# A change to a kernel

A Trainium2 kernel in raw Bass. Each change is traced through the code before it is run; then its result is given, and at the end why.

## The inputs

From the reference program:

~~~python
kernel_name = 'mk_perceiver_d1_seqx_r2_65d88d'
~~~

The reference program's inputs, by name, type and shape:

~~~text
x: float32 [1, 512, 512]
ctx_1024: float32 [1, 8192, 512]
L0_xattn_Wq: float32 [512, 1024]
L0_xattn_bq: float32 [1024]
L0_xattn_Wk: float32 [512, 1024]
L0_xattn_bk: float32 [1024]
L0_xattn_Wv: float32 [512, 1024]
L0_xattn_bv: float32 [1024]
L0_xattn_Wo: float32 [1024, 512]
L0_xattn_bo: float32 [512]
L0_attn_norm1_w: float32 [512]
L0_attn_norm2_w: float32 [512]
L0_attn_in_proj_w: float32 [2048, 512]
L0_attn_conv_w: float32 [1024, 1, 4]
L0_attn_conv_b: float32 [1024]
L0_attn_x_proj_w: float32 [64, 1024]
L0_attn_dt_proj_w: float32 [1024, 32]
L0_attn_dt_proj_b: float32 [1024]
L0_attn_A_log: float32 [1024, 16]
L0_attn_D: float32 [1024]
L0_attn_out_proj_w: float32 [512, 1024]
L0_attn_w1: float32 [2048, 512]
L0_attn_w3: float32 [2048, 512]
L0_attn_w2: float32 [512, 2048]
L0_ffn_router_w: float32 [16, 512]
L0_ffn_gate_up_w: float32 [16, 512, 1024]
L0_ffn_down_w: float32 [16, 512, 512]
L0_ffn_shared_gate_w: float32 [1024, 512]
L0_ffn_shared_up_w: float32 [1024, 512]
L0_ffn_shared_down_w: float32 [512, 1024]
~~~

## The kernel

This version passes the check below. Parts that the changes do not touch are left out, as marked.

~~~python
import math
import numpy as np
import concourse.bass as bass
from concourse import mybir
from contextlib import ExitStack
F32 = mybir.dt.float32
F16 = mybir.dt.float16
ALU = mybir.AluOpType
ACT = mybir.ActivationFunctionType
AX = mybir.AxisListType
P = 128
T = 512
D = 512
TT = T // P
DC = D // P
SA = 16.0
SW = 256.0
class Chain:
    def __init__(self, eng, sem):
        self.eng, self.sem, self.n = eng, sem, 0
    def inc(self, ins):
        self.n += 1
        return ins.then_inc(self.sem, 1)
    def wait(self):
        self.eng.wait_ge(self.sem, self.n)
    def done(self, ins):
        self.inc(ins)
# ... lines 28 to 36 left out
    def sb(self, name, shape, dt=F32):
        return self.ctx.enter_context(self.nc.sbuf_tensor(f"{self.prefix}_{name}", shape, dt))
    def ps(self, name, shape, dt=F32):
        return self.ctx.enter_context(self.nc.psum_tensor(f"{self.prefix}_{name}", shape, dt))
    def sem(self, name):
        self.sems.append(self.nc.alloc_semaphore(f"{self.prefix}_{name}"))
        return self.sems[-1]
def identity(nc, pool, tile, made):
    nc.gpsimd.memset(tile[:, :], 0.0).then_inc(made, 1)
    pool.wait_ge(made, 1)
    nc.gpsimd.affine_select(out=tile[:, :], in_=tile[:, :], compare_op=ALU.not_equal, fill=1.0,
                            base=0, pattern=[[-1, P]], channel_multiplier=1).then_inc(made, 1)
NH = 16
DH = 64
S = 8192
CK = 512
NCK = S // CK
PAIRS = NH // 2
KT = S // P
WC = 2048
TW = 3
WT = TW * (NCK // 2 - 1)
def latent_queries(nc, keep, x, wq, bq, wk, wv, bk, ctxT, q_dram):
    with ExitStack() as ctx:
        m = Space(nc, ctx, "lq")
        N = NH * DH
        xs = m.sb("xs", [P, TT, D])
        rows = Rows(m)
        xn = m.sb("xn", [P, TT, D])
        xh, xl = (m.sb(n, [P, DC, T], F16) for n in ("xh", "xl"))
        wf = [m.sb(f"wf{i}", [P, DC, N // 2]) for i in range(3)]
# ... lines 68 to 85 stand in the diff
        los = (wl, keep.wkl, keep.wvl)
        @block.sync
        def _(sp):
            sp.dma_start(xs[:, :, :], x.rearrange("(t p) d -> p t d", p=P)).then_inc(x_in, 16)
            for n, (w, cols) in enumerate(halves):
                if n >= 3:
                    sp.wait_ge(wl_ready, n - 2)
                src = (wq, wk, wv)[w].rearrange("(c p) n -> p c n", p=P)
                sp.dma_start(wf[n % 3][:, :, :], src[:, :, cols]).then_inc(w_in[n % 3], 16)
                if n == 1:
                    sp.dma_start(bqc[:, :], bq).then_inc(b_in, 16)
            sp.dma_start(keep.bkc[:, :], bk).then_inc(c_in, 16)
            for n in range(2):
                sp.dma_start(keep.cf[n][:, :, :], ctxT.rearrange("(c p) s -> p c s", p=P)[:, :, n * CK:(n + 1) * CK]
                             ).then_inc(c_in, 16)
            for js in (slice(0, 4), slice(4, 8)):
                sp.wait_ge(ql_ready, js.stop)
                for s, q in enumerate((qh, ql)):
                    sp.dma_start(q_dram[s].rearrange("(j p) t -> p j t", p=P)[:, js, :], q[:, js, :]).then_inc(q_out, 16)
            sp.wait_ge(c_in, 48)
            sp.wait_ge(q_out, 64)
# ... lines 107 to 116 stand in the diff
                w, cols = halves[n]
                act.wait_ge(w_in[n % 3], 16 * (n // 3 + 1))
                nc.scalar.activation(his[w][:, :, cols], wf[n % 3][:, :, :], ACT.Copy, scale=SW).then_inc(wh_ready, 1)
            act.wait_ge(var_ready, 1)
            nc.scalar.activation(rows.sd[:, :], rows.var[:, :], ACT.Sqrt).then_inc(sd_ready, 1)
            split(0)
            for c in range(DC):
                act.wait_ge(xT_ready, c + 1)
                nc.scalar.activation(xh[:, c, :], xT[:, c, :], ACT.Copy, scale=SA).then_inc(xh_ready, 1)
            split(1)
            split(2)
            act.wait_ge(b_ready, 1)
            for j in range(PAIRS):
                act.wait_ge(q_ready, j + 1)
                if j >= 4:
                    act.wait_ge(ql_ready, j - 3)
                nc.scalar.activation(qf[:, j % 4, :], qp[:, j % 4, :], ACT.Identity, bias=bqs[:, j:j + 1],
                                     scale=1.0 / SW).then_inc(qf_ready, 1)
                act.wait_ge(qf_ready, j + 1)
                nc.scalar.activation(qh[:, j, :], qf[:, j % 4, :], ACT.Copy).then_inc(qh_ready, 1)
                if j % 2 and j < 6:
                    split(3 + j // 2)
            act.wait_ge(c_in, 48)
            nc.scalar.activation(keep.ch[0][:, :, :], keep.cf[0][:, :, :], ACT.Copy, scale=SA).then_inc(ch_ready, 1)
        @block.vector
        def _(dve):
            own = Chain(dve, own_dve)
            def split(n):
                w, cols = halves[n]
                dve.wait_ge(wh_ready, n + 1)
                nc.vector.scalar_tensor_tensor(los[w][:, :, cols], wf[n % 3][:, :, :], SW, his[w][:, :, cols],
                                               ALU.mult, ALU.subtract).then_inc(wl_ready, 1)
            dve.wait_ge(x_in, 16)
            row_factor(nc, dve, own, xs, *rows.all, var_ready, sd_ready, 1, 1e-5, False)
            for t in range(TT):
                nc.vector.tensor_scalar(xn[:, t, :], xs[:, t, :], rows.mv[:, t, 0:1], rows.rs[:, t:t + 1],
                                        ALU.subtract, ALU.mult).then_inc(xn_ready, 1)
            dve.wait_ge(b_in, 16)
            nc.vector.tensor_scalar(bqs[:, :], bqc[:, :], SA, None, ALU.mult).then_inc(b_ready, 1)
            split(0)
            for c in range(DC):
                dve.wait_ge(xh_ready, c + 1)
                nc.vector.scalar_tensor_tensor(xl[:, c, :], xT[:, c, :], SA, xh[:, c, :], ALU.mult,
                                               ALU.subtract).then_inc(xl_ready, 1)
# ... lines 161 to 170 stand in the diff
                if j % 2 and j < 6:
                    split(3 + j // 2)
            dve.wait_ge(c_in, 48)
            nc.vector.tensor_scalar(keep.bks[:, :], keep.bkc[:, :], SA, None, ALU.mult)
            dve.wait_ge(ch_ready, 1)
            nc.vector.scalar_tensor_tensor(keep.cl[0][:, :, :], keep.cf[0][:, :, :], SA, keep.ch[0][:, :, :],
                                           ALU.mult, ALU.subtract)
        @block.tensor
        def _(pe):
            pe.wait_ge(made, 2)
            pe.wait_ge(xn_ready, TT)
            transpose_rows(nc, xn, xT, ident, xT_ready)
            pe.wait_ge(xl_ready, DC)
            for j in range(PAIRS):
                if j % 4 == 0:
                    pe.wait_ge(wl_ready, j // 4 + 1)
                if j >= 4:
                    pe.wait_ge(qf_ready, j - 3)
                cols = slice(j * P, (j + 1) * P)
                product(nc, qp[:, j % 4, :], [p for c in range(DC) for p in
                                              three(wh[:, c, cols], wl[:, c, cols], xh[:, c, :], xl[:, c, :])]
                        ).then_inc(q_ready, 1)
LOG_P_MAX = math.log(256.0)
ONE_K = 256.0
SCORE = 1.0 / (SA * SA * 8)
def context_keys_values(nc, keep, ctxT, kd, vd, m_dram, wpack, wsplit):
    with ExitStack() as ctx:
        m = Space(nc, ctx, "kv")
        cf, ch, cl, bks = keep.cf, keep.ch, keep.cl, keep.bks
        kf = m.sb("kf", [P, 4, CK])
        ksh, ksl = ([m.sb(f"{n}{i}", [P, PAIRS, CK], F16) for i in range(2)] for n in ("ksh", "ksl"))
        vs = [m.sb(f"vs{i}", [P, NH, CK // P, 2 * DH], F16) for i in range(2)]
        tf = [m.sb(f"tf{i}", [P, WC]) for i in range(TW)]
        th, tl = ([m.sb(f"{n}{i}", [P, WC], F16) for i in range(TW)] for n in ("th", "tl"))
        mx = m.sb("mx", [P, NCK * NH * TT])
        mr, negm = m.sb("mr", [P, NH * TT]), m.sb("negm", [P, NH * TT])
        mrow = m.sb("mrow", [NH * TT, P], F16)
        ident = m.sb("ident", [P, P])
        kp, vp = m.ps("kp", [P, 2, CK]), m.ps("vp", [P, 2, CK])
# ... lines 210 to 216 stand in the diff
        k_ready, s1_ready = m.sem("k_ready"), m.sem("s1_ready")
        kf_ready, kl_ready, vl_ready, s1_max = m.sem("kf_ready"), m.sem("kl_ready"), m.sem("vl_ready"), m.sem("s1_max")
        tl_ready, v_ready = m.sem("tl_ready"), m.sem("v_ready")
        kh_ready, vh_ready = m.sem("kh_ready"), m.sem("vh_ready")
        k_out = [m.sem(f"k_out{i}") for i in range(2)]
        v_out = [m.sem(f"v_out{i}") for i in range(2)]
        mr_ready, negm_ready, mt_ready, mrow_ready, m_out = (
# ... lines 224 to 230 stand in the diff
            with eng.Fori(0, NCK // 2 - 1) as i:
                for odd in (1, 0):
                    chunk(i * 2 + (2 - odd), odd, i + (1 - odd), i, {2: 0, 6: 1} if odd else {4: 2})
            chunk(NCK - 1, 1, NCK // 2 - 1, None, {})
        @block.sync
        def _(sp):
            with sp.Fori(0, NCK // 2 - 1) as i:
                for odd in (1, 0):
                    sp.wait_ge(ch_ready, i * 2 + (2 - odd))
                    sp.wait_ge(cl_ready, i * 2 + (2 - odd))
                    sp.dma_start(cf[1 - odd][:, :, :],
                                 ctx_v[:, :, bass.ds(i * (2 * CK) + (3 - odd) * CK, CK)]).then_inc(c_in[1 - odd], 16)
                    for e in ((0, 1) if odd else (2,)):
                        sp.wait_ge(tl_ready, i * TW + e + 1)
                        sp.dma_start(tf[e][:, :], wpack[bass.ds(i * TW + e, 1), :, :]
                                     .rearrange("o p n -> (o p) n")).then_inc(t_in[e], 16)
            sp.wait_ge(mrow_ready, 1)
            sp.dma_start(m_dram.rearrange("(r p) -> r p", p=P), mrow[:, :]).then_inc(m_out, 16)
            sp.wait_ge(m_out, 16)
            for e in range(TW):
                sp.wait_ge(t_out[e], 32 * (NCK // 2))
            for par in range(2):
                sp.wait_ge(k_out[par], 64 * (NCK // 2 + 1))
# ... lines 254 to 260 stand in the diff
                act.wait_ge(k_out[par], 64 * (uses + 1))
                act.wait_ge(v_out[par], 16 * (uses + 1))
                for n in range(8):
                    act.wait_ge(k_ready, PAIRS * g + n + 1)
                    act.wait_ge(kl_ready, PAIRS * g + n + 1)
                    nc.scalar.activation(kf[:, n % 4, :], kp[:, n % 2, :], ACT.Identity,
                                         bias=bks[:, n:n + 1], scale=1.0 / SW).then_inc(kf_ready, 1)
                    act.wait_ge(kf_ready, PAIRS * g + n + 1 + 2)
                    nc.scalar.activation(ksh[par][:, n, :], kf[:, n % 4, :], ACT.Copy).then_inc(kh_ready, 1)
                    act.wait_ge(v_ready, VT * g + n + 2)
                    kt, half = n // 2, n % 2
                    nc.scalar.activation(
                        vs[par][:, half * 8:(half + 1) * 8, kt, 0:DH],
                        vp[:, n % 2, :].rearrange("p (h d) -> p h d", d=DH), ACT.Copy,
                        scale=1.0 / SW).then_inc(vh_ready, 1)
                    if n == 0 and (i is not None or g == 0):
                        nxt = 1 - par
                        act.wait_ge(c_in[nxt], 16 * (uses + 1) + 16 * par)
                        nc.scalar.activation(ch[nxt][:, :, :], cf[nxt][:, :, :], ACT.Copy,
                                             scale=SA).then_inc(ch_ready, 1)
                    if n in tiles:
                        e = tiles[n]
                        act.wait_ge(t_in[e], 16 * (i + 1))
                        act.wait_ge(t_out[e], 32 * (i + 1))
                        nc.scalar.activation(th[e][:, :], tf[e][:, :], ACT.Copy, scale=SW).then_inc(th_ready, 1)
                act.wait_ge(kl_ready, PAIRS * (g + 1) + 4)
                for s, ks in enumerate((ksh, ksl)):
                    for hd in range(2):
                        act.dma_start(kd[s].rearrange("d (j e) n -> d j e n", e=2)[:, :, hd, bass.ds(g * CK, CK)],
                                      ks[par][hd * DH:(hd + 1) * DH, :, :]).then_inc(k_out[par], 16)
                act.wait_ge(vl_ready, VT * (g + 1) + 2)
                act.dma_start(vd.rearrange("h p s -> p h s")[:, :, bass.ds(g * CK, CK)],
                              vs[par].rearrange("p h t c -> p h (t c)")).then_inc(v_out[par], 16)
                for e in tiles.values():
                    act.wait_ge(tl_ready, i * TW + e + 1 + TW)
                    for s, t in enumerate((th, tl)):
                        act.dma_start(wsplit[s].rearrange("p w n -> p (w n)")[:, bass.ds(i * (TW * WC) + e * WC, WC)],
                                      t[e][:, :]).then_inc(t_out[e], 16)
            chunks(act, chunk)
            act.wait_ge(mt_ready, 1)
            nc.scalar.activation(mrow[:, :], kp[0:NH * TT, 0, 0:P], ACT.Copy).then_inc(mrow_ready, 1)
        @block.vector
        def _(dve):
            dve.sem_inc(kf_ready, 2)
            dve.sem_inc(kl_ready, 4)
            dve.sem_inc(vl_ready, 2)
            dve.sem_inc(s1_max, 2)
            dve.sem_inc(tl_ready, TW)
            dve.sem_inc(v_ready, 1)
            for par in range(2):
                dve.sem_inc(k_out[par], 64)
                dve.sem_inc(v_out[par], 16)
                dve.sem_inc(c_in[par], 16)
            dve.sem_inc(ch_ready, 1)
# ... lines 315 to 380 stand in the diff
                for n in range(8):
                    pe.wait_ge(kf_ready, PAIRS * g + n + 1)
# ... lines 383 to 404 stand in the diff
RING = 8
LAG = 2
HP = KT // 2
HD = HP // 2
NQ = 4
DVE_HI = (2, 5, 7)
def act_highs(n):
    return n // 8 * (8 - len(DVE_HI)) + sum(k not in DVE_HI for k in range(n % 8))
def attention(nc, keep, q_dram, m_dram, kd, vd, sums):
    with ExitStack() as ctx:
        m = Space(nc, ctx, "at")
        qh = m.sb("qh", [P, NH * T], F16)
        ql = m.sb("ql", [P, NH * T], F16)
        k_cur = m.sb("k_cur", [P, S], F16)
        k_one = m.sb("k_one", [P, S], F16)
        vs = m.sb("vs", [P, KT, P], F16)
        ones = m.sb("ones", [P, 32], F16)
        pf = m.sb("pf", [P, RING, 2, T])
        ph, pl = (m.sb(n, [P, RING, 2, T], F16) for n in ("ph", "pl"))
# ... lines 424 to 436 left out
        def _(sp):
            src = q_dram.rearrange("s (h d) t -> s d h t", d=DH)
            def load_queries(first, end, sem):
                for q, s, at in ((qh, 0, 0), (ql, 1, 0), (qh, 0, DH)):
                    sp.dma_start(q[at:at + DH, first * T:end * T].rearrange("d (h t) -> d h t", t=T),
                                 src[s][:, first:end, :]).then_inc(sem, 16)
            def load_keys(n, q):
                cols = slice(q * QK, (q + 1) * QK)
                for k, s, at in ((k_cur, 0, 0), (k_cur, 1, DH), (k_one, 0, 0)):
                    sp.dma_start(k[at:at + DH, cols],
                                 kd[s].rearrange("d h n -> d (h n)")[:, bass.ds(n * S + q * QK, QK)]).then_inc(k_in[q], 16)
            def load_values(n, q):
                sp.dma_start(vs[:, q * 2 * QP:(q + 1) * 2 * QP, :].rearrange("p k c -> p (k c)"),
                             vd.rearrange("h p s -> p h s")[:, bass.ds(n, 1), q * QK:(q + 1) * QK]
                             .rearrange("p h s -> p (h s)")).then_inc(v_in[q], 16)
            load_queries(0, 1, q_in)
            for q in range(NQ):
                load_keys(0, q)
                if q == 0:
                    sp.wait_ge(ql_zero, 1)
                    sp.dma_start(ql[DH:DH + 1, :], m_dram.rearrange("(o n) -> o n", o=1)).then_inc(q_in, 16)
                load_values(0, q)
            load_queries(1, NH, q_rest_in)
# ... lines 460 to 465 left out
            def store(j, e):
# ... lines 467 to 470 left out
                for n in range(2):
                    sp.dma_start(keep.heads[n].rearrange("p j t -> p (j t)")[e * DH:(e + 1) * DH, bass.ds(j * T, T)],
                                 parts[n * DH:(n + 1) * DH, 0, :]).then_inc(o_out, 16)
# ... lines 474 to 480 left out
            sp.wait_ge(o_out, 48 * NH + 48)
# ... lines 482 to 502 left out
        def _(act):
# ... lines 504 to 508 left out
            def pair(h, s):
# ... lines 510 to 512 left out
                nc.scalar.activation(pf[:, s % RING, :, :], st[:, s % 2, :, :], ACT.Exp,
                                     scale=SCORE).then_inc(pf_ready, 1)
# ... lines 515 to 518 left out
        def _(dve):
            nc.vector.memset(ql[DH:P, :], 0.0).then_inc(ql_zero, 1)
# ... lines 521 to 524 left out
            def pair(h, s):
# ... lines 526 to 533 left out
                nc.vector.tensor_tensor(pl[:, s % RING, :, :], pf[:, s % RING, :, :], ph[:, s % RING, :, :],
                                        ALU.subtract).then_inc(pl_ready, 1)
# ... lines 536 to 542 left out
        def _(pe):
            def values(h, d):
# ... lines 545 to 554 left out
                for s in both:
                    for e in range(2):
                        for c in range(2):
                            to = slice(e * DH + c * 32, e * DH + (c + 1) * 32)
                            nc.tensor.matmul(acc[to, 0, :], vs[:, 2 * s + e, c * 32:(c + 1) * 32],
                                             pl[:, s % RING, e, :], start=False, stop=(s == HP - 1),
                                             tile_position=(0, to.start))
                for s in both:
                    if s == 0:
                        pe.wait_ge(acc_read, h * 2 + 2)
                    for n, (p, half) in enumerate((p, half) for p in (ph, pl) for half in range(2)):
                        last = nc.tensor.matmul(acc[n * 32:(n + 1) * 32, 1, :], ones[:, :], p[:, s % RING, half, :],
                                                start=(s == 0), stop=(s == HP - 1), tile_position=(0, n * 32))
                    last.then_inc(pv_done, 1)
            def scores(h, ahead, w):
                g = (h + ahead) * HP + w
                if ahead and w == 0:
                    pe.wait_ge(q_rest_in, 48)
                if w % QP == 0:
                    pe.wait_ge(k_in[w // QP], 48 * (h + ahead + 1))
                    pe.wait_ge(const_ready, 3 + 2 * (w // QP))
                if not isinstance(g, int) or g >= 2:
                    pe.wait_ge(pf_ready, g - 1)
                q = bass.ds((h + ahead) * T, T)
                for e in range(2):
                    tile = slice((2 * w + e) * P, (2 * w + e + 1) * P)
                    nc.tensor.matmul(st[:, w % 2, e, :], k_cur[:, tile], qh[:, q], start=True, stop=False)
                    last = nc.tensor.matmul(st[:, w % 2, e, :], k_one[:, tile], ql[:, q], start=False, stop=True)
                last.then_inc(st_ready, 1)
# ... lines 584 to 601 left out
def load_split(eng, wsplit, where, hi, lo, sem):
    at, n = where
    for s, t in enumerate((hi, lo)):
        eng.dma_start(t, wsplit[s][:, at:at + n, :].rearrange("p w n -> p (w n)")).then_inc(sem, 16)
UNSCALE = 1.0 / (SA * SW)
def row_factor(nc, dve, own, src, st, mv, var, sd, rs, tmp, var_ready, sd_ready, n, eps, rms):
# ... lines 608 to 613 left out
    if rms:
        own.done(nc.vector.tensor_tensor(tmp[:, :], mv[:, :, 0], mv[:, :, 0], ALU.mult))
        own.done(nc.vector.tensor_tensor(tmp[:, :], tmp[:, :], mv[:, :, 1], ALU.add))
        nc.vector.tensor_scalar(var[:, :], tmp[:, :], eps, None, ALU.add).then_inc(var_ready, 1)
    else:
        nc.vector.tensor_scalar(var[:, :], mv[:, :, 1], eps, None, ALU.add).then_inc(var_ready, 1)
# ... lines 620 to 631 left out
def transpose_rows(nc, src, dst, ident, ready):
    for c in range(DC):
        for t in range(TT):
            last = nc.tensor.transpose(dst[:, c, t * P:(t + 1) * P], src[:, t, c * P:(c + 1) * P], ident[:, :])
        last.then_inc(ready, 1)
def product(nc, out, pairs, start=True, stop=True):
    for n, (a, b) in enumerate(pairs):
        last = nc.tensor.matmul(out, a, b, start=(start and n == 0), stop=(stop and n == len(pairs) - 1))
    return last
def three(ah, al, bh, bl):
    return [(ah, bh), (ah, bl), (al, bh)]
def project_attention(nc, keep, x, sums, r_dram, bv, bo, n1w, wsplit):
    with ExitStack() as ctx:
# ... lines 645 to 652 left out
        rows = Rows(m)
# ... lines 654 to 663 left out
        hT_ready, hh_ready, hl_ready, made = m.sem("hT_ready"), m.sem("hh_ready"), m.sem("hl_ready"), m.sem("made")
        block = ctx.enter_context(nc.Block())
        @block.sync
        def _(sp):
# ... lines 668 to 676 left out
            for n, js in enumerate(r_parts):
                for hd in range(2):
                    src = r_dram.rearrange("(j e t) -> j e t", e=2, t=T)[js, hd, :].partition_broadcast(DH)
                    sp.dma_start(rb[hd * DH:(hd + 1) * DH, js, :], src).then_inc(rb_in[n], 16)
# ... lines 681 to 687 left out
        def _(act):
# ... lines 689 to 692 left out
            for n in range(2):
                act.wait_ge(var_ready, n + 1)
                nc.scalar.activation(rows.sd[:, :], rows.var[:, :], ACT.Sqrt).then_inc(sd_ready, 1)
# ... lines 696 to 699 left out
        def _(dve):
# ... lines 701 to 706 left out
            nc.vector.tensor_scalar(bvs[:, :], bvc[:, :], SA, None, ALU.mult).then_inc(consts, 1)
            nc.vector.tensor_scalar(nws[:, :], nw[:, :], SA, None, ALU.mult).then_inc(consts, 1)
# ... lines 709 to 712 left out
            def low(j):
                dve.wait_ge(oh_ready, j + 1)
                nc.vector.scalar_tensor_tensor(ol[:, j, :], a0[:, j, :], bvs[:, j:j + 1], oh[:, j, :],
                                               ALU.add, ALU.subtract).then_inc(ol_ready, 1)
# ... lines 717 to 742 left out
            for c in range(DC):
                dve.wait_ge(hh_ready, c + 1)
                nc.vector.scalar_tensor_tensor(keep.hl[:, c, :], hT[:, c, :], nws[:, c:c + 1], keep.hh[:, c, :],
                                               ALU.mult, ALU.subtract).then_inc(hl_ready, 1)
        @block.tensor
        def _(pe):
            pe.wait_ge(made, 2)
            pe.wait_ge(w_in, 32)
            for j in range(PAIRS):
                pe.wait_ge(ol_ready, j + 1)
                for t in range(TT):
                    tok = slice(t * P, (t + 1) * P)
                    last = product(nc, yp[:, t, :], three(oh[:, j, tok], ol[:, j, tok], woh[:, j, :], wol[:, j, :]),
# ... lines 756 to 761 left out
DIC = DI // P
DS = 16
DR = 32
HN = 4
PASSES = DS // HN
# ... lines 767 to 769 left out
def mamba_inputs(nc, keep, convw, convb, dtb, xd_dram, wsplit):
    with ExitStack() as ctx:
# ... lines 772 to 779 left out
        ds = m.sb("ds", [3 * DR, T], F16)
# ... lines 781 to 797 left out
        def _(sp):
# ... lines 799 to 802 left out
            for n, s in enumerate((0, 1, 0)):
                at = DIC * 64 + 64
# ... lines 805 to 815 left out
        def _(act):
# ... lines 817 to 823 left out
            after = {c + 1 + c // 2: c for c in range(DIC)}
# ... lines 825 to 850 left out
        def _(dve):
# ... lines 852 to 858 left out
            for f in range(DIC):
# ... lines 860 to 862 left out
                for k in range(1, 4):
                    ins = nc.vector.scalar_tensor_tensor(c, xp[:, f, k:k + T], cw[:, f, k:k + 1], c, ALU.mult, ALU.add)
# ... lines 865 to 883 left out
        def _(pe):
            def x_proj(c):
                pe.wait_ge(xil_ready, c + 1)
                last = product(nc, xdp[:, :], three(xpw[0][:, c, :], xpw[1][:, c, :], xih[:, c, :], xil[:, c, :]),
# ... lines 888 to 911 left out
def mamba_scan(nc, keep, a_log, dskip, xd_dram, wsplit):
    with ExitStack() as ctx:
# ... lines 914 to 926 left out
        in_sem, made, a_ready, zero_ready = m.sem("in_sem"), m.sem("made"), m.sem("a_ready"), m.sem("zero_ready")
        da_ready, scanned, hc_ready, summed = (m.sem(n) for n in ("da_ready", "scanned", "hc_ready", "summed"))
        xk_ready = m.sem("xk_ready")
        c_in = [m.sem(f"c_in{q}") for q in range(PASSES)]
# ... lines 931 to 948 left out
        def _(act):
# ... lines 950 to 956 left out
            for i, (f, q) in enumerate(passes):
# ... lines 958 to 964 left out
                for n in range(HN):
                    s = q * HN + n
                    last = nc.scalar.activation(da[i % 2][:, n, 1:], keep.delta[:, f, 1:], ACT.Exp,
# ... lines 968 to 1013 left out
        def _(pe):
            def out_proj(j):
                pe.wait_ge(yl_ready, j + 1)
                for t in range(TT):
                    tok = slice(t * P, (t + 1) * P)
                    last = product(nc, op[:, t, :], three(keep.yh[:, j, tok], keep.yl[:, j, tok], wh[:, j, :], wl[:, j, :]),
# ... lines 1020 to 1023 left out
            for i, (f, q) in enumerate(passes):
# ... lines 1025 to 1030 left out
                for n in range(HN):
                    last = nc.tensor.matmul(yp[:, f % 2, :], ident[:, :], hs[i % 2][:, n, :],
# ... lines 1033 to 1043 left out
    for n, at in enumerate((W.W1[0], W.W3[0])):
# ... lines 1045 to 1047 left out
def second_norm(nc, keep, n2w, wsplit):
    with ExitStack() as ctx:
        m = Space(nc, ctx, "mo")
        nw, nws, h = m.sb("nw", [P, DC]), m.sb("nws", [P, DC]), m.sb("h", [P, TT, D])
        rows = Rows(m)
        ident = m.sb("ident", [P, P])
        hT = m.ps("hT", [P, DC, T])
        next_in, n_in, own_dve, made = (m.sem(n) for n in ("next_in", "n_in", "own_dve", "made"))
# ... lines 1056 to 1105 left out
def gated_mlp(nc, keep, wsplit, gate_up, down):
    with ExitStack() as ctx:
# ... lines 1108 to 1113 left out
        rows = Rows(m)
# ... lines 1115 to 1131 left out
        def _(act):
# ... lines 1133 to 1143 left out
            nc.scalar.activation(ex.gh[0], ex.gf[0], ACT.Copy, scale=SW).then_inc(next_h, 1)
            act.wait_ge(var_ready, 1)
            nc.scalar.activation(rows.sd[:, :], rows.var[:, :], ACT.Sqrt).then_inc(sd_ready, 1)
        @block.vector
        def _(dve):
            own = Chain(dve, own_dve)
            def low(f):
                dve.wait_ge(mh_ready, f + 1)
                nc.vector.tensor_tensor(ml[:, f, :], mf[:, f % 2, :], mh[:, f, :], ALU.subtract).then_inc(ml_ready, 1)
# ... lines 1153 to 1165 left out
            nc.vector.scalar_tensor_tensor(ex.gl[0], ex.gf[0], SW, ex.gh[0], ALU.mult,
                                           ALU.subtract).then_inc(next_l, 1)
# ... lines 1168 to 1178 left out
        def _(pe):
# ... lines 1180 to 1194 left out
            for t in range(TT):
                tok = slice(t * P, (t + 1) * P)
                for j in range(DFC):
                    if t == 0:
                        pe.wait_ge(ml_ready, j + 1)
                    last = product(nc, op[:, t, :], three(mh[:, j, tok], ml[:, j, tok], w2h[:, j, :], w2l[:, j, :]),
                                   start=(j == 0), stop=(j == DFC - 1))
                last.then_inc(o_ready, 1)
def route(nc, keep, gates, wsplit):
    with ExitStack() as ctx:
# ... lines 1205 to 1212 left out
        w_in, made, rank_ready, own_dve = m.sem("w_in"), m.sem("made"), m.sem("rank_ready"), m.sem("own_dve")
# ... lines 1214 to 1217 left out
        def _(sp):
            at = DIC * 64
            for s, r in enumerate((rh, rl)):
                sp.dma_start(r.rearrange("p c n -> p (c n)"), wsplit[s][:, W.SMALL[0], at:at + DC * NE]).then_inc(w_in, 16)
# ... lines 1222 to 1228 left out
        def _(act):
            for c in range(DC):
                act.wait_ge(hT_ready, c + 1)
                nc.scalar.activation(keep.hh[:, c, :], hT[:, c, :], ACT.Copy, scale=SA).then_inc(hh_ready, 1)
# ... lines 1233 to 1235 left out
        def _(dve):
            own = Chain(dve, own_dve)
            for c in range(DC):
                dve.wait_ge(hh_ready, c + 1)
                nc.vector.scalar_tensor_tensor(keep.hl[:, c, :], hT[:, c, :], SA, keep.hh[:, c, :],
                                               ALU.mult, ALU.subtract).then_inc(hl_ready, 1)
# ... lines 1242 to 1262 left out
        def _(pe):
            pe.wait_ge(made, 2)
# ... lines 1265 to 1272 left out
def experts(nc, keep, gates, gate_up, down, out):
    with ExitStack() as ctx:
# ... lines 1275 to 1316 left out
        def _(act):
            def split_down(par, p):
                cs = slice(2 * p, 2 * p + 2)
                nc.scalar.activation(dh[par][:, cs, :], df[par][:, cs, :], ACT.Copy, scale=SW).then_inc(dh_ready, 1)
            def split_next(e, par, turn, j):
                nxt = 1 - par
                if j == 0:
                    act.wait_ge(g_in[nxt], (turn + 1) * 16)
                if j < 2:
                    for c in (2 * j, 2 * j + 1):
                        nc.scalar.activation(gh[nxt][:, c, :], gf[nxt][:, c, :], ACT.Copy, scale=SW).then_inc(gh_ready, 1)
                else:
                    if j == 2:
                        act.wait_ge(d_in[nxt], (turn + 1) * 16)
# ... lines 1331 to 1349 left out
        def _(dve):
# ... lines 1351 to 1354 left out
            def split_down(e, par, p):
                cs = slice(2 * p, 2 * p + 2)
                dve.wait_ge(dh_ready, e * 2 + p + 1)
                nc.vector.scalar_tensor_tensor(dl[par][:, cs, :], df[par][:, cs, :], SW, dh[par][:, cs, :], ALU.mult,
                                               ALU.subtract).then_inc(dl_ready, 1)
            def split_next(e, par, j):
                nxt = 1 - par
                if j < 2:
                    for c in (2 * j, 2 * j + 1):
                        dve.wait_ge(gh_ready, e * DC + c + 1)
                        nc.vector.scalar_tensor_tensor(gl[nxt][:, c, :], gf[nxt][:, c, :], SW, gh[nxt][:, c, :],
                                                       ALU.mult, ALU.subtract).then_inc(gl_ready, 1)
                else:
                    split_down(e + 1, nxt, j - 2)
            def low(e, par, j):
                dve.wait_ge(mh_ready, e * EHC + j + 1)
                nc.vector.tensor_tensor(ml[par][:, j, :], mf[:, j, :], mh[par][:, j, :], ALU.subtract).then_inc(ml_ready, 1)
            def add(e):
                for t in range(TT):
                    dve.wait_ge(o_ready, e * TT + t + 1)
                    dve.wait_ge(o_read, e * TT + t + 1)
                    nc.vector.scalar_tensor_tensor(keep.x1[:, t, :], op[:, t, :], gates[:, t, bass.ds(e, 1)],
                                                   keep.x1[:, t, :], ALU.mult, ALU.add).then_inc(o_read, 1)
            def body(e, par, turn, kind):
                for j in range(EHC):
# ... lines 1380 to 1383 left out
                    nc.vector.scalar_tensor_tensor(mf[:, j, :], up[:, j % 2, :], SA * UNSCALE, sg[:, j, :], ALU.mult,
# ... lines 1385 to 1387 left out
                    if j == 2 and kind != "first":
                        add(e - 1)
                    if kind != "last":
# ... lines 1391 to 1395 left out
            add(NX - 1)
        @block.tensor
        def _(pe):
            def down_proj(e, par):
                pe.wait_ge(dl_ready, e * 2 + 2)
                for t in range(TT):
                    tok = slice(t * P, (t + 1) * P)
                    pe.wait_ge(o_read, e * TT + t + 1)
                    for j in range(EHC):
                        if t == 0:
                            pe.wait_ge(ml_ready, e * EHC + j + 1)
                        last = product(nc, op[:, t, :], three(mh[par][:, j, tok], ml[par][:, j, tok],
                                                              dh[par][:, j, :], dl[par][:, j, :]),
                                       start=(j == 0), stop=(j == EHC - 1))
                    last.then_inc(o_ready, 1)
            def body(e, par, turn, kind):
                pe.wait_ge(gl_ready, e * DC + DC)
                for j in range(EHC):
                    for half, bank, free, ready in ((0, gp, sg_ready, g_ready), (1, up, mf_ready, u_ready)):
                        cols = slice(half * EH + j * P, half * EH + (j + 1) * P)
                        pe.wait_ge(free, e * EHC + j + 1)
                        product(nc, bank[:, j % 2, :], [p for c in range(DC) for p in
# ... lines 1418 to 1425 left out
    pass
def program(nc, x, ctxT, wq, bq, wk, bk, wv, bv, bo, n1w, n2w, convw, convb, dtb, a_log, dskip, wpack, gate_up,
            down, out):
    def scratch(name, shape, dt=F32):
        return nc.dram_tensor(name, shape, dt).ap()
    q_dram = scratch("q_dram", [2, NH * DH, T], F16)
    kd = scratch("kd", [2, DH, NH, S], F16)
    vd = scratch("vd", [NH, P, S], F16)
    wsplit = scratch("wsplit", [2, P, WT, WC], F16)
    sums = scratch("sums", [4, NH * T])
    m_dram = scratch("m_dram", [NH * T], F16)
    r_dram = scratch("r_dram", [NH * T])
    xd_dram = scratch("xd_dram", [2 * DS, T])
    with ExitStack() as outer:
# ... lines 1440 to 1446 stand in the diff
        latent_queries(nc, keep, x, wq, bq, wk, wv, bk, ctxT, q_dram)
        context_keys_values(nc, keep, ctxT, kd, vd, m_dram, wpack, wsplit)
    with ExitStack() as outer:
        m = Space(nc, outer, "keep")
        keep = Keep()
        keep.big = [m.sb(f"big{i}", [P, 4 * WC], F16) for i in range(2)]
        keep.heads = [b[:, :].bitcast(F32).rearrange("p (j t) -> p j t", t=T) for b in keep.big]
        attention(nc, keep, q_dram, m_dram, kd, vd, sums)
        keep.big += [m.sb(f"big{i}", [P, 4 * WC], F16) for i in (2, 3)]
        keep.x1, keep.a = m.sb("x1", [P, TT, D]), m.sb("a", [P, TT, D])
        keep.hidden = m.sb("hidden", [P, 2 * DC, T], F16)
        keep.hh, keep.hl = keep.hidden[:, 0:DC, :], keep.hidden[:, DC:2 * DC, :]
        gates = m.sb("gates", [P, TT, NX])
        project_attention(nc, keep, x, sums, r_dram, bv, bo, n1w, wsplit)
        with ExitStack() as inner:
            m = Space(nc, inner, "mamba")
            keep.xin, keep.zs, keep.delta = (m.sb(n, [P, DIC, T]) for n in ("xin", "zs", "delta"))
            keep.yh, keep.yl = (m.sb(n, [P, DIC, T], F16) for n in ("yh", "yl"))
            mamba_inputs(nc, keep, convw, convb, dtb, xd_dram, wsplit)
            with ExitStack() as output:
                keep.outl = Space(nc, output, "output").sb("outl", [P, DIC, D], F16)
# ... lines 1468 to 1474 left out
def layout(inputs):
# ... lines 1476 to 1479 left out
    def rows(w):
        return w.reshape(-1, P, w.shape[1]).transpose(1, 0, 2).reshape(P, -1)
    dtw = np.concatenate([b("dt_proj_w").T, np.zeros((P - DR, DI), np.float32)])
    small = np.concatenate([rows(b("x_proj_w").T), rows(f("router_w").T), dtw], axis=1)
    small = np.concatenate([small, np.zeros((P, WC - small.shape[1]), np.float32)], axis=1)
    packed = np.concatenate([rows(g("Wo")), rows(b("in_proj_w").T), rows(b("w1").T), rows(b("w3").T),
                             rows(b("w2").T), rows(b("out_proj_w").T), small], axis=1)
    packed = np.concatenate([packed, np.zeros((P, WT * WC - packed.shape[1]), np.float32)], axis=1)
# ... lines 1488 to 1491 left out
    out = dict(
# ... lines 1493 to 1496 left out
        wpack=packed.reshape(P, WT, WC).transpose(1, 0, 2), gate_up=gate_up, down=down)
# ... lines 1498 to 1509 left out
~~~

## The check

Each version is built for the chip and then run in the instruction-level simulator with its race detector on. The run must end, and the outputs must be finite and agree with the reference within bounds. A version can fail by a data race, a semaphore race, a deadlock, NaN or inf, wrong values, a read of memory that it has not written, or a refusal by the build. The simulator fills memory that was never written with NaN and refuses most reads of bytes that still belong to an earlier tile.

## Change 1, to the kernel above

~~~diff
--- before.py
+++ after.py
@@ -68,18 +68,18 @@
         wh, wl = (m.sb(n, [P, DC, N], F16) for n in ("wh", "wl"))
         bqc, bqs = m.sb("bqc", [P, PAIRS]), m.sb("bqs", [P, PAIRS])
         qf = m.sb("qf", [P, 4, T])
-        qh, ql = (m.sb(n, [P, PAIRS, T], F16) for n in ("qh", "ql"))
+        qh, ql = keep.qh, m.sb("ql", [P, PAIRS, T], F16)
         ident = m.sb("ident", [P, P])
         xT = m.ps("xT", [P, DC, T])
         qp = m.ps("qp", [P, 4, T])
-        x_in, b_in, made, zero = m.sem("x_in"), m.sem("b_in"), m.sem("made"), m.sem("zero")
+        x_in, b_in, made = m.sem("x_in"), m.sem("b_in"), m.sem("made")
         w_in = [m.sem(f"w_in{i}") for i in range(3)]
         var_ready, sd_ready, xn_ready = m.sem("var_ready"), m.sem("sd_ready"), m.sem("xn_ready")
         xT_ready, xh_ready, xl_ready = m.sem("xT_ready"), m.sem("xh_ready"), m.sem("xl_ready")
         wh_ready, wl_ready, own_dve = m.sem("wh_ready"), m.sem("wl_ready"), m.sem("own_dve")
         b_ready, q_ready, qf_ready = m.sem("b_ready"), m.sem("q_ready"), m.sem("qf_ready")
         qh_ready, ql_ready, q_out = m.sem("qh_ready"), m.sem("ql_ready"), m.sem("q_out")
-        c_in, ch_ready, qz_ready = m.sem("c_in"), m.sem("ch_ready"), m.sem("qz_ready")
+        c_in, ch_ready = m.sem("c_in"), m.sem("ch_ready")
         block = ctx.enter_context(nc.Block())
         halves = [(w, slice(h * N // 2, (h + 1) * N // 2)) for w in range(3) for h in range(2)]
         his = (wh, keep.wkh, keep.wvh)
@@ -107,10 +107,6 @@
         @block.gpsimd
         def _(pool):
             identity(nc, pool, ident, made)
-            pool.wait_ge(made, 2)
-            nc.gpsimd.memset(keep.qz[0][DH:P, :, :], 0.0).then_inc(zero, 1)
-            pool.wait_ge(zero, 1)
-            nc.gpsimd.memset(keep.qz[1][0:DH, :, :], 0.0).then_inc(zero, 1)
         @block.scalar
         def _(act):
             def split(n):
@@ -161,10 +157,6 @@
             split(1)
             split(2)
             for j in range(PAIRS):
-                dve.wait_ge(qf_ready, j + 1)
-                for e in range(2):
-                    half = slice(e * DH, (e + 1) * DH)
-                    nc.vector.tensor_copy(keep.qz[e][half, j, :], qf[half, j % 4, :]).then_inc(qz_ready, 1)
                 dve.wait_ge(qh_ready, j + 1)
                 nc.vector.tensor_tensor(ql[:, j, :], qf[:, j % 4, :], qh[:, j, :],
                                         ALU.subtract).then_inc(ql_ready, 1)
@@ -210,7 +202,7 @@
         s1 = m.ps("s1", [P, 4, CK])
         t_in = [m.sem(f"t_in{i}") for i in range(TW)]
         t_out = [m.sem(f"t_out{i}") for i in range(TW)]
-        th_ready = m.sem("th_ready")
+        th_ready, ts_ready, cs_ready = m.sem("th_ready"), m.sem("ts_ready"), m.sem("cs_ready")
         made = m.sem("made")
         c_in = [m.sem(f"c_in{i}") for i in range(2)]
         ch_ready, cl_ready = m.sem("ch_ready"), m.sem("cl_ready")
@@ -224,7 +216,6 @@
             m.sem(n) for n in ("mr_ready", "negm_ready", "mt_ready", "mrow_ready", "m_out"))
         block = ctx.enter_context(nc.Block())
         VT = 2 * (CK // P)
-        MG = 4
         ctx_v = ctxT.rearrange("(c p) s -> p c s", p=P)
         def chunks(eng, chunk):
             chunk(0, 0, 0, None, {})
@@ -254,7 +245,30 @@
                 sp.wait_ge(v_out[par], 16 * (NCK // 2 + 1))
         @block.gpsimd
         def _(pool):
+            def chunk(g, par, uses, i, tiles):
+                nxt = 1 - par
+                for n in range(8):
+                    after = n == 1 and (i is not None or g == 0)
+                    if after:
+                        pool.wait_ge(ch_ready, g + 2)
+                    e = tiles.get(n - 1)
+                    if e is not None:
+                        pool.wait_ge(th_ready, i * TW + e + 1)
+                    pool.wait_ge(kh_ready, PAIRS * g + n + 1)
+                    nc.gpsimd.tensor_tensor(ksl[par][:, n, :], kf[:, n % 4, :], ksh[par][:, n, :],
+                                            ALU.subtract).then_inc(kl_ready, 1)
+                    if after:
+                        nc.gpsimd.tensor_scalar(cf[nxt][:, :, :], cf[nxt][:, :, :], SA, None, ALU.mult).then_inc(cs_ready, 1)
+                        pool.wait_ge(cs_ready, g + 1)
+                        nc.gpsimd.tensor_tensor(cl[nxt][:, :, :], cf[nxt][:, :, :], ch[nxt][:, :, :],
+                                                ALU.subtract).then_inc(cl_ready, 1)
+                    if e is not None:
+                        nc.gpsimd.tensor_scalar(tf[e][:, :], tf[e][:, :], SW, None, ALU.mult).then_inc(ts_ready, 1)
+                        pool.wait_ge(ts_ready, i * TW + e + 1)
+                        nc.gpsimd.tensor_tensor(tl[e][:, :], tf[e][:, :], th[e][:, :],
+                                                ALU.subtract).then_inc(tl_ready, 1)
             identity(nc, pool, ident, made)
+            chunks(pool, chunk)
         @block.scalar
         def _(act):
             def chunk(g, par, uses, i, tiles):
@@ -315,66 +329,48 @@
             dve.sem_inc(cl_ready, 1)
             for e in range(TW):
                 dve.sem_inc(t_out[e], 32)
-            def maxima(g, n, groups):
+            def maxima(g, n):
                 if n == 0 and isinstance(g, int) and g == 0:
                     return
-                for q in groups:
-                    dve.wait_ge(s1_ready, g * (PAIRS * MG) + (n - 1) * MG + q + 1)
-                    at = 2 * (n - 1) * TT + q * 2
-                    nc.vector.reduce_max(mx[:, bass.ds(g * (NH * TT) + at, 2)], s1[:, (q % 2) * 2:(q % 2) * 2 + 2, :],
+                for t in range(TT):
+                    dve.wait_ge(s1_ready, g * (PAIRS * TT * 2) + ((n - 1) * TT + t + 1) * 2)
+                    at = 2 * ((n - 1) * TT + t)
+                    nc.vector.reduce_max(mx[:, bass.ds(g * (NH * TT) + at, 2)], s1[:, (t % 2) * 2:(t % 2) * 2 + 2, :],
                                          AX.X).then_inc(s1_max, 1)
             def chunk(g, par, uses, i, tiles):
-                nxt = 1 - par
-                def half_split(n, p):
-                    if n == 1 and (i is not None or g == 0):
-                        dve.wait_ge(ch_ready, g + 2)
-                        cs = slice(2 * p, 2 * p + 2)
-                        ins = nc.vector.scalar_tensor_tensor(cl[nxt][:, cs, :], cf[nxt][:, cs, :], SA, ch[nxt][:, cs, :],
-                                                             ALU.mult, ALU.subtract)
-                        if p:
-                            ins.then_inc(cl_ready, 1)
-                    if n - 1 in tiles:
-                        e = tiles[n - 1]
-                        dve.wait_ge(th_ready, i * TW + e + 1)
-                        cs = slice(p * WC // 2, (p + 1) * WC // 2)
-                        ins = nc.vector.scalar_tensor_tensor(tl[e][:, cs], tf[e][:, cs], SW, th[e][:, cs], ALU.mult,
-                                                             ALU.subtract)
-                        if p:
-                            ins.then_inc(tl_ready, 1)
                 for n in range(8):
-                    maxima(g, n, (0, 1))
-                    dve.wait_ge(kh_ready, PAIRS * g + n + 1)
-                    nc.vector.tensor_tensor(ksl[par][:, n, :], kf[:, n % 4, :], ksh[par][:, n, :],
-                                            ALU.subtract).then_inc(kl_ready, 1)
-                    half_split(n, 0)
-                    maxima(g, n, (2, 3))
+                    maxima(g, n)
                     dve.wait_ge(vh_ready, VT * g + n + 1)
                     kt, half = n // 2, n % 2
                     hs = slice(half * 8, (half + 1) * 8)
                     nc.vector.scalar_tensor_tensor(
                         vs[par][:, hs, kt, DH:2 * DH], vp[:, n % 2, :].rearrange("p (h d) -> p h d", d=DH),
                         1.0 / SW, vs[par][:, hs, kt, 0:DH], ALU.mult, ALU.subtract).then_inc(vl_ready, 1)
-                    half_split(n, 1)
             chunks(dve, chunk)
-            maxima(NCK, 0, range(MG))
-            dve.wait_ge(s1_max, NCK * PAIRS * MG + 2)
+            maxima(NCK, 0)
+            dve.wait_ge(s1_max, NCK * PAIRS * TT + 2)
             nc.vector.reduce_max(mr[:, :], mx.rearrange("p (c n) -> p n c", c=NCK), AX.X).then_inc(mr_ready, 1)
             dve.wait_ge(mr_ready, 1)
-            nc.vector.tensor_scalar(negm[:, :], mr[:, :], -1.0 / ONE_K, LOG_P_MAX / SCORE / ONE_K, ALU.mult,
-                                    ALU.add).then_inc(negm_ready, 1)
+            nc.vector.tensor_scalar(negm.rearrange("p (j e t) -> p j t e", e=2, t=TT),
+                                    mr.rearrange("p (j t e) -> p j t e", e=2, t=TT), -1.0 / ONE_K,
+                                    LOG_P_MAX / SCORE / ONE_K, ALU.mult, ALU.add).then_inc(negm_ready, 1)
         @block.tensor
         def _(pe):
-            def scores(g, par, n, q):
+            def scores(g, par, n, ts):
                 if n == 0 and isinstance(g, int) and g == 0:
                     return
                 j, keys = (n - 1) % PAIRS, ksh[par if n else 1 - par]
+                for t in ts:
+                    for e in range(2):
+                        rows = slice(e * DH, (e + 1) * DH)
+                        nc.tensor.matmul(s1[:, (t % 2) * 2 + e, :], keep.qh[rows, j, t * P:(t + 1) * P],
+                                         keys[rows, j, :], start=True, stop=True,
+                                         tile_position=(rows.start, 0)).then_inc(s1_ready, 1)
+            def scores_free(g, n, t):
+                if n == 0 and isinstance(g, int) and g == 0:
+                    return
                 pe.wait_ge(kh_ready, PAIRS * g + n)
-                pe.wait_ge(s1_max, g * (PAIRS * MG) + (n - 1) * MG + q + 1)
-                for e in range(2):
-                    t = (q % 2) * 2 + e
-                    last = nc.tensor.matmul(s1[:, t, :], keep.qz[q // 2][:, j, t * P:(t + 1) * P],
-                                            keys[:, j, :], start=True, stop=True)
-                last.then_inc(s1_ready, 1)
+                pe.wait_ge(s1_max, g * (PAIRS * TT) + (n - 1) * TT + t + 1)
             def chunk(g, par, uses, i, tiles):
                 pe.wait_ge(ch_ready, g + 1)
                 pe.wait_ge(cl_ready, g + 1)
@@ -383,22 +379,23 @@
                     cols = slice(n * P, (n + 1) * P)
                     pairs = [p for c in range(DC) for p in three(keep.wkh[:, c, cols], keep.wkl[:, c, cols],
                                                                  ch[par][:, c, :], cl[par][:, c, :])]
-                    product(nc, kp[:, n % 2, :], pairs[:6], stop=False)
-                    scores(g, par, n, 0)
-                    product(nc, kp[:, n % 2, :], pairs[6:], start=False).then_inc(k_ready, 1)
-                    scores(g, par, n, 1)
+                    product(nc, kp[:, n % 2, :], pairs[:-1], stop=False)
+                    scores_free(g, n, 1)
+                    product(nc, kp[:, n % 2, :], pairs[-1:], start=False).then_inc(k_ready, 1)
+                    scores(g, par, n, (0, 1))
                     pe.wait_ge(vl_ready, VT * g + n + 1)
                     kt, half = n // 2, n % 2
                     tok, cols = slice(kt * P, (kt + 1) * P), slice(half * 512, (half + 1) * 512)
                     pairs = [p for c in range(DC) for p in three(ch[par][:, c, tok], cl[par][:, c, tok],
                                                                  keep.wvh[:, c, cols], keep.wvl[:, c, cols])]
-                    product(nc, vp[:, n % 2, :], pairs[:6], stop=False)
-                    scores(g, par, n, 2)
-                    product(nc, vp[:, n % 2, :], pairs[6:], start=False).then_inc(v_ready, 1)
-                    scores(g, par, n, 3)
+                    product(nc, vp[:, n % 2, :], pairs[:-1], stop=False)
+                    scores_free(g, n, 3)
+                    product(nc, vp[:, n % 2, :], pairs[-1:], start=False).then_inc(v_ready, 1)
+                    scores(g, par, n, (2, 3))
             chunks(pe, chunk)
-            for q in range(MG):
-                scores(NCK, 0, 0, q)
+            for ts in ((0, 1), (2, 3)):
+                scores_free(NCK, 0, ts[1])
+                scores(NCK, 0, 0, ts)
             pe.wait_ge(made, 2)
             pe.wait_ge(negm_ready, 1)
             nc.tensor.transpose(kp[0:NH * TT, 0, 0:P], negm[:, :], ident[:, :]).then_inc(mt_ready, 1)
@@ -1440,7 +1437,7 @@
         m = Space(nc, outer, "first")
         keep = Keep()
         keep.wkh, keep.wkl, keep.wvh, keep.wvl = (m.sb(n, [P, DC, NH * DH], F16) for n in ("wkh", "wkl", "wvh", "wvl"))
-        keep.qz = [m.sb(f"qz{i}", [P, PAIRS, T], F16) for i in range(2)]
+        keep.qh = m.sb("qh", [P, PAIRS, T], F16)
         keep.cf = [m.sb(f"cf{i}", [P, DC, CK]) for i in range(2)]
         keep.ch, keep.cl = ([m.sb(f"{n}{i}", [P, DC, CK], F16) for i in range(2)] for n in ("ch", "cl"))
         keep.bkc, keep.bks = m.sb("bkc", [P, PAIRS]), m.sb("bks", [P, PAIRS])
~~~

### Trace

**Step 1. The hunks in order.**
- `latent_queries`, buffers: `qh` becomes `keep.qh`. Semaphores `zero` and `qz_ready` go.
- `latent_queries`, Pool: both `qz` memsets go.
- `latent_queries`, Vector: the `qz` copies and their `qf_ready` wait go.
- `context_keys_values`: `ts_ready` and `cs_ready` added, `MG` dropped.
- Pool gets `chunk`: the `ksl` subtraction, in-place scale of `cf[nxt]` then `cl[nxt]`, in-place scale of `tf[e]` then `tl[e]`.
- Vector: loses those splits. `maxima` runs over t, `mx` order becomes (j, t, e), and `negm` is permuted back.
- Tensor: scores use 64-row halves of `keep.qh` and `ksh` at `tile_position=(rows.start, 0)`, one `s1_ready` increment per matmul. Products are cut before their last pair.
- `program`: `keep.qh` replaces the two `qz` tensors.

**Step 2. Query side.** Is `keep.qh` written before use? ScalarE writes it with `nc.scalar.activation(qh[:, j, :], qf[:, j % 4, :], ACT.Copy)` for j = 0..7, and the local name `qh` is bound to `keep.qh`. The key block is built later. The removed Vector wait on `qf_ready` is covered by `dve.wait_ge(qh_ready, j + 1)`, since ScalarE waited on `qf_ready` first. Reuse of `qf` still waits on `ql_ready, j - 3`. No printed line waits on `zero` or `qz_ready`. Memory falls: 16 KiB per partition of `qz` goes and 8 KiB of `qh` moves outward.

**Step 3. Pool and `kf`/`ksl`.** `kl_ready` starts at 4. ScalarE at pair n waits for 8g+n+1, so subtraction n-4 has finished before `kf[n % 4]` is rewritten. Pool waits `kh_ready >= 8g+n+1`, which follows ScalarE's write and read of `kf`. The store waits `kl_ready >= 8(g+1)+4`, all eight of the chunk. Overwriting `ksl[par]` is behind ScalarE's `k_out[par]` wait, carried by `kh_ready`.

**Step 4. Can Vector's initial increments race with Pool's new ones?** Pool's first `kl_ready` increment needs `kh_ready` 1, which needs ScalarE past `kl_ready >= 1`, which only Vector's 4 can meet. For `cl_ready`, Pool needs `ch_ready >= 2`. ScalarE gives it after `k_ready`, which TensorE gives after `cl_ready >= 1`. For `tl_ready`, Pool needs `th_ready`, after `t_in`, after sync's `tl_ready >= 1`. Each seed comes causally first.

**Step 5. In-place `cf`.** At g=0, nxt=1: ScalarE waits `c_in[1] >= 16`, casts, and `ch_ready` becomes 2. Pool waits for 2, scales, waits `cs_ready >= 1`, subtracts, and `cl_ready` becomes 2. Sync's load of chunk 3 into `cf[1]` (i=0, odd=0) waits for both at 2. At g=1, nxt=0: ScalarE waits `c_in[0] >= 32` (seed 16 plus the load of chunk 2), then `ch_ready` 3, `cs_ready` 2, `cl_ready` 3. Sync at i=1, odd=1 waits for 3. At g=14 the counts are 16, 15, 16; g=15 does none. So no raw value is loaded over, or read after scaling by, the cast. Multiplying by 16 is exact, so the low part is unchanged.

Could `cl[nxt]` be overwritten while TensorE reads it for chunk g-1? The cast follows `k_ready >= 8g+1`, so TensorE has left g-1, and Pool follows the cast.

**Step 6. In-place `tf`.** Tiles {2:0, 6:1} act on Pool at n=3 and n=7, and {4:2} at n=5. The `th_ready` target i*3+e+1 matches ScalarE's order 0, 1, 2, and `ts_ready` does too. With seed 3, i=0, e=0 raises `tl_ready` to 4. Sync's i=1, e=0 reload waits for 4 and ScalarE's store waits for 0+0+1+3 = 4. At i=6, e=2: 21 for `th_ready`, 24 for the store. `tl[e]` is protected by ScalarE's `t_out[e]` wait before `th_ready`. Same-queue dependencies on Pool have explicit waits, which satisfies the Trainium skill's warning in "GPSIMD Engine Reference" that consecutive Pool instructions are not a barrier. All Pool operands are in SBUF.

**Step 7. `s1` counts.** Let G = 32g+4(n-1)+t. Its bank pair is t%2, last read by reduction G-2. With seed 2, reuse needs `s1_max >= G+1`; `scores_free(g, n, 1)` and `(g, n, 3)` wait exactly that for the later t, covering the earlier. Vector waits 64g+((n-1)*4+t+1)*2, two increments per t. At g=0, n=1, t=0 this is 2, with banks 0 and 1 written. At g=3, n=4, t=3 it is 192+32 = 224. The final t=3 gives 1024+0 = 1024 = 16*8*8 increments. The last `s1_max` wait is 16*8*4+2 = 514.

**Step 8. Do row tiles meet in one bank?** `(t % 2) * 2 + e` puts the row-0 tile in banks 0 and 2 and the row-64 tile in 1 and 3, always. The Trainium skill's PSUM page forbids different row tiles in one bank at once; here they never share one. Both operands start at partition 0 or 64, matching `tile_position`. Each matmul uses `start=True`, so no partial sum is at stake. "TensorE: Matmul & The Clock Gate" states that matmuls complete in program order, so a count of increments names specific matmuls.

**Step 9. Does the new schedule deadlock?** In the key product n, TensorE waits for `kh_ready >= 8g+n`, pair n-1. ScalarE can make it, since `k_ready` n-1 and `v_ready` n-2 are already given. It also waits for 4(n-1) reductions when g=0, those of `maxima(g, n-1)`, whose four score groups were all issued in TensorE's step n-1. In the value product at t=3, two more reductions are needed, fed by scores (0, 1) just issued. Vector is then past `vl` n-1, which needs `v_ready` for n-1, already issued. The product's `vl_ready` wait 8g+n+1 with seed 2 needs only index n-2. Pool's waits on `ch_ready` at n=1 and on `th_ready` at n=3, 5, 7 refer to ScalarE work done at the preceding n, while ScalarE has four `kf` slots of slack. ScalarE's chunk-end waits need only Pool's n=7. No cycle appears.

**Step 10. Reuse of `ksh`.** At n=0 the keys are `ksh[1 - par]`, pair 7, guarded by `kh_ready >= 8g`. ScalarE rewrites that slot at the end of chunk g+1, many `k_ready` values later.

**Step 11. Order of maxima.** `mx` column is 64g + 8j + 2t + e. `mr` is (j t e); `negm` viewed as `(j e t) -> j t e` receives (2j+e)*4+t, which is the head-major layout that `m_dram` stores. For n=0, the offset 64g-8+2t is pair 7 of the previous chunk. The view has three free dimensions with equal shapes on both sides. Contracting one 64-row half equals contracting 128 rows with zeros in the other.

**Step 12. Weighing.** No fault was found. The riskiest new access is Pool's in-place scale of `cf[nxt]` and `tf[e]` beside ScalarE's read and sync's reload. It is closed by `pool.wait_ge(ch_ready, g + 2)`, `pool.wait_ge(th_ready, i * TW + e + 1)`, and sync's `cl_ready` and `tl_ready` waits. What remains open is the builder's handling of the row-tiled matmul and the mixed-dtype Pool operations. The forecast is that the version passes.

Verdict before the run: it passes the check (chance of passing: 88 in 100).

### Result

The version passed the check. It also gave the right result on a Trainium2 chip.

## Why change 1 passed

A near version was refused by the build:

~~~text
ValueError: I-448: Engine Pool is invalid for TensorScalarPtr instruction. Must be DVE. A scalar_tensor_tensor runs only on the Vector engine (DVE), and the compiler refuses the program. Use nc.vector.scalar_tensor_tensor
  line 246, in context_keys_values: @block.gpsimd
  line 267, in _: chunks(pool, chunk)
  line 221, in chunks: chunk(0, 0, 0, None, {})
  line 261, in chunk: nc.gpsimd.scalar_tensor_tensor(cl[nxt][:, :, :], cf[nxt][:, :, :], SA, ch[nxt][:, :, :],
~~~

From that version to this one:

~~~diff
--- before.py
+++ after.py
@@ -203,5 +203,5 @@
         t_in = [m.sem(f"t_in{i}") for i in range(TW)]
         t_out = [m.sem(f"t_out{i}") for i in range(TW)]
-        th_ready = m.sem("th_ready")
+        th_ready, ts_ready, cs_ready = m.sem("th_ready"), m.sem("ts_ready"), m.sem("cs_ready")
         made = m.sem("made")
         c_in = [m.sem(f"c_in{i}") for i in range(2)]
@@ -259,9 +259,13 @@
                                             ALU.subtract).then_inc(kl_ready, 1)
                     if after:
-                        nc.gpsimd.scalar_tensor_tensor(cl[nxt][:, :, :], cf[nxt][:, :, :], SA, ch[nxt][:, :, :],
-                                                       ALU.mult, ALU.subtract).then_inc(cl_ready, 1)
+                        nc.gpsimd.tensor_scalar(cf[nxt][:, :, :], cf[nxt][:, :, :], SA, None, ALU.mult).then_inc(cs_ready, 1)
+                        pool.wait_ge(cs_ready, g + 1)
+                        nc.gpsimd.tensor_tensor(cl[nxt][:, :, :], cf[nxt][:, :, :], ch[nxt][:, :, :],
+                                                ALU.subtract).then_inc(cl_ready, 1)
                     if e is not None:
-                        nc.gpsimd.scalar_tensor_tensor(tl[e][:, :], tf[e][:, :], SW, th[e][:, :], ALU.mult,
-                                                       ALU.subtract).then_inc(tl_ready, 1)
+                        nc.gpsimd.tensor_scalar(tf[e][:, :], tf[e][:, :], SW, None, ALU.mult).then_inc(ts_ready, 1)
+                        pool.wait_ge(ts_ready, i * TW + e + 1)
+                        nc.gpsimd.tensor_tensor(tl[e][:, :], tf[e][:, :], th[e][:, :],
+                                                ALU.subtract).then_inc(tl_ready, 1)
             identity(nc, pool, ident, made)
             chunks(pool, chunk)
@@ -366,4 +370,5 @@
                 if n == 0 and isinstance(g, int) and g == 0:
                     return
+                pe.wait_ge(kh_ready, PAIRS * g + n)
                 pe.wait_ge(s1_max, g * (PAIRS * TT) + (n - 1) * TT + t + 1)
             def chunk(g, par, uses, i, tiles):
~~~

The easiest place to break was the move of the low-part splits from Vector to Pool. The kernel before the change did those for `cl` and `tl` each in two half-size `nc.vector.scalar_tensor_tensor` instructions, one per call of `half_split`. The rule that decides comes from the message: "A scalar_tensor_tensor runs only on the Vector engine (DVE)". The near version wrote `nc.gpsimd.scalar_tensor_tensor(cl[nxt][:, :, :], ...)` and was refused there. The same form for `tl[e]` stood behind it, not reached.

This version issues `nc.gpsimd.tensor_scalar` in place, then `nc.gpsimd.tensor_tensor`, both accepted. The split makes a new write and a new read on Pool; `pool.wait_ge(cs_ready, g + 1)` and `pool.wait_ge(ts_ready, i * TW + e + 1)` order them. A version without those waits was not run. The diff also adds `pe.wait_ge(kh_ready, PAIRS * g + n)` in `scores_free`, which makes TensorE wait for the `ksh` pair that the scores read. The refusal at the build says nothing about that wait.

The in-place scale also destroys the raw value. ScalarE must cast first, which `pool.wait_ge(ch_ready, g + 2)` and the `th_ready` wait ensure. Sync's `cl_ready` and `tl_ready` waits hold back the reload. Scaling by 16 or 256 is exact, so the low part is the same.

The trace in hindsight. Steps 5 and 6 carry the forecast: they order the cast, the in-place scale, the subtraction and the reload. Their counts hold on recount (16, 15, 16 at g=14; 21 and 24 at i=6, e=2), as do 224, 1024 and 514 in step 7.

Step 9 is false in "ScalarE's chunk-end waits need only Pool's n=7": `act.wait_ge(vl_ready, VT * (g + 1) + 2)` also needs Vector's n=7. TensorE supplies that work in its own step 7, so no cycle follows.

Step 6 checks Pool's operand memory but not which instructions Pool may run. Step 12 left that open, with the row-tiled matmul; the pass and the chip run settle both.

To carry over. When work moves from Vector to Pool, check that Pool may run each instruction: `scalar_tensor_tensor` may not. If it is split into an in-place scale and a subtraction, check the wait between the two, the cast before the scale, and the reload after the subtraction.
